# A change to a kernel

A Trainium2 kernel in raw Bass. Each change is traced through the code before it is run; then its result is given, and at the end why.

## The inputs

From the reference program:

~~~python
kernel_name = 'mk_recurrent_d1_jaxref_r4_5c8bf4'
~~~

The reference program's inputs, by name, type and shape:

~~~text
L0_attn_x: float32 [8, 512, 256]
L0_attn_W1q: float32 [256, 256]
L0_attn_b1q: float32 [256]
L0_attn_W2q: float32 [256, 256]
L0_attn_b2q: float32 [256]
L0_attn_W1k: float32 [256, 256]
L0_attn_b1k: float32 [256]
L0_attn_W2k: float32 [256, 256]
L0_attn_b2k: float32 [256]
L0_attn_W1v: float32 [256, 256]
L0_attn_b1v: float32 [256]
L0_attn_W2v: float32 [256, 256]
L0_attn_b2v: float32 [256]
L0_attn_ln_w: float32 [256]
L0_attn_ln_b: float32 [256]
L0_ffn_W1: float32 [1024, 256]
L0_ffn_b1: float32 [1024]
L0_ffn_W2: float32 [256, 1024]
L0_ffn_b2: float32 [256]
~~~

## The kernel

This version passes the check below. Parts that the changes do not touch are left out, as marked.

~~~python
import concourse.bass as bass
from concourse import mybir
from contextlib import ExitStack
FP32 = mybir.dt.float32
FP32R = mybir.dt.float32r
ALU = mybir.AluOpType
ACT = mybir.ActivationFunctionType
P = 128
B, T, C = 8, 512, 256
F = 4 * C
TT = T // P
CK = C // P
# ... lines 13 to 15 left out
FULL = (("hi", "hi"), ("lo", "hi"), ("hi", "lo"))
AT_L1, AT_K, AT_V, AT_F1, AT_D, AT_S, AT_Y0, AT_Y1, AT_O, AT_Y2 = 0, 6, 8, 10, 18, 19, 23, 24, 25, 29
FILLS, BANKS = 32, 8
AT_NONE = (30, 31)
ORDER = (2, 3, 0, 1, 4, 5)
AT_X0, AT_X1 = 2, 30
S_COLS = [T - j * P for j in range(TT)]
# ... lines 23 to 29 stand in the diff
        def sb(name, shape, dt=FP32):
            return ctx.enter_context(nc.sbuf_tensor(name, shape, dt))
        def sem(name):
            return ctx.enter_context(nc.semaphore(name))
        ident = sb("ident", [P, P])
        ones = sb("ones", [P, P])
# ... lines 36 to 39 left out
        row = sb("row", [P, 4, C])
        w = {"hi": sb("w_hi", [P, 5, CK, C], FP32R), "lo": sb("w_lo", [P, 5, CK, C], FP32R)}
        z_bias = sb("z_bias", [P, CK])
        d_weight = sb("d_weight", [P, CK])
# ... lines 44 to 46 left out
        abs_sum = sb("abs_sum", [P, 2])
        thr = sb("thr", [P, 2])
        neg_thr = sb("neg_thr", [P, 2])
        x_all = sb("x_all", [P, B, TT, C])
        xn = sb("xn", [P, TT, C])
# ... lines 52 to 54 left out
        v = {"hi": sb("v_hi", [P, TT, C], FP32R), "lo": sb("v_lo", [P, TT, C], FP32R)}
# ... lines 56 to 58 left out
        x_mean, x_rstd = x_norm[:, 0], x_norm[:, 1]
        x_var = sb("x_var", [P, TT])
        small = sb("small", [P, 48])
        eps, v_shift, o_ms = small[:, 0:1], small[:, 8:8 + CK + 1], small[:, 16:16 + TT]
# ... lines 63 to 65 left out
        x_norm_all = xn[:].rearrange("p t c -> p (t c)")
        x_mean_all, x_rstd_all = (x_norm_all.rearrange("q (p n t) -> q n t p", n=2, t=TT)[:, n] for n in range(2))
        xT = {"hi": sb("xT_hi", [P, CK, T], FP32R), "lo": sb("xT_lo", [P, CK, T], FP32R)}
        raw_qkv = sb("raw_qkv", [P, 6, CK, C])
        g = {"hi": sb("g_hi", [P, 6, T], FP32R), "lo": sb("g_lo", [P, 6, T], FP32R)}
        r = {"hi": sb("r_hi", [P, FT, T], FP32R), "lo": sb("r_lo", [P, FT, T], FP32R)}
        z = {"hi": sb("z_hi", [P, CK, T], FP32R), "lo": sb("z_lo", [P, CK, T], FP32R)}
        e32 = sb("e32", [P, T])
        e = {"hi": sb("e_hi", [P, T], FP32R), "lo": sb("e_lo", [P, T], FP32R)}
        d = sb("d", [P, TT])
        s32 = sb("s32", [P, sum(S_COLS)])
        s = {"hi": sb("s_hi", [P, sum(S_COLS)], FP32R), "lo": sb("s_lo", [P, sum(S_COLS)], FP32R)}
# ... lines 78 to 84 stand in the diff
        raw1 = x_all[:, RAW1:RAW1 + 2].rearrange("p a t c -> p (a t c)").rearrange("p (k f) -> p k f", k=CK)
        raw2 = x_all[:, RAW2:RAW2 + 2].rearrange("p a t c -> p (a t c)").rearrange("p (f c) -> p f c", f=FT)
        flags = s32[:]
        FQ = 5
# ... lines 89 to 102 stand in the diff
        x_stats_made, x_var_made, x_rstd_made, xn_made = (
            sem("x_stats_made"), sem("x_var_made"), sem("x_rstd_made"), sem("xn_made"))
        x0_stats_made, x0_var_made, x0_rstd_made = (
            [sem(f"{n}{h}") for h in range(2)] for n in ("x0_stats_made", "x0_var_made", "x0_rstd_made"))
        b2q_beside, wq_hi_made, wq_split, wv_hi_made, wv_split, bias_read, xn1_made = (
            sem("b2q_beside"), sem("wq_hi_made"), sem("wq_split"), sem("wv_hi_made"), sem("wv_split"),
            sem("bias_read"), sem("xn1_made"))
        less_made, more_made, w2_rest_quantized = sem("less_made"), sem("more_made"), sem("w2_rest_quantized")
        xT_summed, l1_summed, f1_summed, z_summed, d_summed, v_summed, y_summed, s_summed, o_summed = (
            sem(n) for n in ("xT_summed", "l1_summed", "f1_summed", "z_summed", "d_summed", "v_summed", "y_summed",
                             "s_summed", "o_summed"))
        l1_whole, f1_whole = sem("l1_whole"), sem("f1_whole")
        d_read, v_read, y_read, s_read, o_read = (
            sem(n) for n in ("d_read", "v_read", "y_read", "s_read", "o_read"))
        xT_loaded, x_norm_stored, x_norm_loaded = sem("xT_loaded"), sem("x_norm_stored"), sem("x_norm_loaded")
        xT_centred, xT_normalised = sem("xT_centred"), sem("xT_normalised")
        xT_hi_made, xT_split = sem("xT_hi_made"), sem("xT_split")
        g_split, r_split = sem("g_split"), sem("r_split")
        e_half, e_made, e_hi_made, e_split = sem("e_half"), sem("e_made"), sem("e_hi_made"), sem("e_split")
        z_hi_made, z_split = sem("z_hi_made"), sem("z_split")
        v_hi_made, v_split = sem("v_hi_made"), sem("v_split")
        s_hi_made, s_split = sem("s_hi_made"), sem("s_split")
        silu_made, s_made, s_gated = sem("silu_made"), sem("s_made"), sem("s_gated")
        v_shift_made, v_centred = sem("v_shift_made"), sem("v_centred")
        o_ms_made, o_var_made, o_rstd_made = sem("o_ms_made"), sem("o_var_made"), sem("o_rstd_made")
        out_made, stored = sem("out_made"), sem("stored")
# ... lines 129 to 132 left out
        def reading_of(at):
            if at in AT_NONE:
                at -= BANKS
            for first, fills, read, per_batch, before in STAGES:
                if first <= at < first + fills:
                    return read, per_batch, before + at - first + 1
        block = ctx.enter_context(nc.Block())
        @block.sync
        def _(sp):
            def load_x(b):
                sp.dma_start(x_all[:, b], x[b].rearrange("(t p) c -> p t c", p=P)).then_inc(x_loaded, 16)
# ... lines 144 to 158 stand in the diff
                sp.wait_ge(x_rstd_made, b)
                sp.dma_start(x_norm_rows[b], x_norm[:]).then_inc(x_norm_stored, 16)
                sp.wait_ge(x_norm_stored, 16 * b - 16)
                sp.dma_start(x_norm_all, x_norm_rows[b].rearrange("(o p) n t -> o (p n t)", o=1).broadcast_to((P, 2 * T))
                             ).then_inc(x_norm_loaded, 16)
            for b in range(2, RAW1):
                sp.wait_ge(x_loaded, 16 * b - 16)
                load_x(b)
            sp.wait_ge(w1_quantized, 2)
            sp.wait_ge(w2_quantized, 1)
            sp.wait_ge(w2_rest_quantized, 1)
            with sp.Fori(RAW1, B) as b:
                sp.wait_ge(x_loaded, 16 * b - 16)
                load_x(b)
            def store(b, t, tiles, ready):
                sp.wait_ge(out_made, ready)
                sp.dma_start(out[b, t * P:(t + tiles) * P].rearrange("(t p) c -> p t c", p=P),
                             x_all[:, b, t:t + tiles]).then_inc(stored, 16)
            sp.wait_ge(xT_summed, 2 * CK)
            with sp.Fori(1, B - 1) as i:
# ... lines 179 to 186 left out
            sp.wait_ge(stored, 16 * (2 * B + 1))
        @block.gpsimd
        def _(pool):
            nc.gpsimd.memset(ident[:], 0.0).then_inc(ident_zero, 1)
            nc.gpsimd.memset(neg_half[:], -0.5).then_inc(consts_made, 1)
            nc.gpsimd.memset(eps, EPS).then_inc(consts_made, 1)
# ... lines 193 to 199 stand in the diff
                                    pattern=[[1, P]], channel_multiplier=-1).then_inc(consts_made, 1)
# ... lines 201 to 207 stand in the diff
                nc.gpsimd.tensor_tensor(x_rstd[:, half], x_var[:, half], neg_half[:, half],
                                        ALU.pow).then_inc(x0_rstd_made[h], 1)
            pool.wait_ge(xn_made, TT)
            pool.wait_ge(qkv_loaded[0], 16)
            nc.gpsimd.tensor_copy(w["hi"][:, 0], raw_qkv[:, 0]).then_inc(wq_hi_made, 1)
# ... lines 213 to 233 stand in the diff
            nc.gpsimd.tensor_copy(w["hi"][:, 4], raw_qkv[:, 5]).then_inc(w2v_hi_made, 1)
# ... lines 235 to 240 stand in the diff
                nc.gpsimd.tensor_scalar(less, raw2[:, rest], neg_thr[:, 1:2], None, ALU.is_lt).then_inc(less_made, 1)
                nc.gpsimd.tensor_scalar(w2q[:, rest], raw2[:, rest], thr[:, 1:2], None, ALU.is_gt).then_inc(more_made, 1)
                pool.wait_ge(less_made, 1)
                pool.wait_ge(more_made, 1)
                nc.gpsimd.tensor_tensor(w2q[:, rest], w2q[:, rest].bitcast(FP32), less,
                                        ALU.subtract).then_inc(w2_rest_quantized, 1)
            def xT_centre(k):
                half = xT32[:, k].rearrange("q (t p) -> q t p", t=TT)
                nc.gpsimd.tensor_tensor(half, half, x_mean_all, ALU.subtract).then_inc(xT_centred, 1)
            def xT_scale(b, k):
                half = xT32[:, k].rearrange("q (t p) -> q t p", t=TT)
                pool.wait_ge(xT_centred, CK * (b - 2) + k + 1)
# ... lines 253 to 261 stand in the diff
                    for k in range(CK):
                        xT_centre(k)
                        xT_scale(i + 1, k)
                if not first:
                    pool.wait_ge(v_read, 2 * i + 2)
                    nc.gpsimd.tensor_tensor(v["hi"][:].rearrange("p t c -> p (t c)"), v32[:].rearrange("p t c -> p (t c)"),
                                            ones[:, 0:1].broadcast_to((P, TT * C)), ALU.mult).then_inc(v_hi_made, 1)
# ... lines 269 to 274 stand in the diff
                    nc.gpsimd.tensor_tensor(o_rstd[:, half], o_var[:, half], neg_half[:, half],
                                            ALU.pow).then_inc(o_rstd_made, 1)
                def offset(h):
                    half = slice(2 * h, 2 * h + 2)
                    pool.wait_ge(o_read, 4 * i + 2 * h + 2)
                    nc.gpsimd.tensor_tensor(gw[:, half], gw[:, half], row[:, ROW_LNB:ROW_LNB + 1].broadcast_to((P, 2, C)),
                                            ALU.add).then_inc(s_made, 1)
                o_rstd_of(0)
                if not last:
                    offset(0)
                o_rstd_of(1)
                if not last:
# ... lines 287 to 293 stand in the diff
            batch(B - 2, second_last=True)
            batch(B - 1, last=True)
        @block.scalar
# ... lines 297 to 303 stand in the diff
            nc.scalar.copy(w2q_raw[:, :, C], col[:, COL_B2:COL_B2 + CK]).then_inc(b2q_beside, 1)
# ... lines 305 to 317 stand in the diff
                                         accum_out=v_shift[:, k:k + 1]).then_inc(v_shift_made, 1)
            def xT_hi(b):
                act.wait_ge(f1_summed, 8 * b)
                for k in range(CK):
# ... lines 322 to 334 stand in the diff
                    b1 = col[:, COL_B1 + m:COL_B1 + m + 1]
                    pre = bank[(AT_L1 + p) % BANKS]
                    nc.scalar.activation(g["hi"][:, m], pre[:], ACT.Gelu, bias=b1)
# ... lines 338 to 345 stand in the diff
                for k in range(CK):
                    act.wait_ge(z_summed, 2 * i + k + 1)
                    nc.scalar.activation(z["hi"][:, k], bank[(AT_K + k) % BANKS][:], ACT.Identity,
                                         bias=z_bias[:, k:k + 1]).then_inc(z_hi_made, 1)
                for f in range(FT):
                    act.wait_ge(f1_summed, 8 * i + f + 1)
                    if first and f == 0:
                        act.wait_ge(abs2_summed, 1)
                    b1 = col[:, COL_F1 + f:COL_F1 + f + 1]
                    pre = bank[(AT_F1 + f) % BANKS]
                    nc.scalar.activation(r["hi"][:, f], pre[:], ACT.Relu, bias=b1)
                    nc.scalar.activation(pre[:], pre[:], ACT.Relu, bias=b1).then_inc(f1_whole, 1)
                if first:
                    act.wait_ge(v_read, 2)
                    nc.scalar.copy(v["hi"][:], v32[:]).then_inc(v_hi_made, 1)
                for j in range(TT):
                    act.wait_ge(s_read, 4 * i + j + 1)
                    at = slice(S_AT[j], S_AT[j] + S_COLS[j])
                    nc.scalar.copy(s["hi"][:, at], s32[:, at]).then_inc(s_hi_made, 1)
                if not (first or last):
                    xT_hi(i + 1)
                if first:
                    act.wait_ge(v_shift_made, CK + 1)
# ... lines 369 to 371 left out
                def squares(h):
                    half = slice(2 * h, 2 * h + 2)
                    for t in (2 * h, 2 * h + 1):
                        act.wait_ge(o_summed, 4 * i + t + 1)
                        nc.scalar.activation(o_square[:, t], bank[(AT_O + t) % BANKS][:, 0:C], ACT.Square, scale=C ** -0.5,
                                             accum_out=o_ms[:, t:t + 1]).then_inc(o_ms_made, 1)
                    act.wait_ge(o_ms_made, 4 * i + 2 * h + 2)
                    nc.scalar.activation(o_var[:, half], o_ms[:, half], ACT.Identity, bias=eps).then_inc(o_var_made, 1)
                def silu(t, tiles, ready):
                    act.wait_ge(y_read, ready)
                    nc.scalar.activation(y[:, t:t + tiles], y[:, t:t + tiles], ACT.Silu).then_inc(silu_made, 1)
# ... lines 383 to 385 left out
                if first:
                    for k in range(CK):
                        act.wait_ge(xT_summed, CK + k + 1)
                        nc.scalar.copy(xT["hi"][:, k], bank[(AT_X1 + k) % BANKS][:]).then_inc(xT_hi_made, 1)
# ... lines 390 to 396 left out
                batch(i)
            batch(B - 1, last=True)
            act.wait_ge(out_made, 2 * B + 1)
# ... lines 400 to 405 stand in the diff
                part, mean, var = part[:, :, tiles], mean[:, tiles], var[:, tiles]
                dve.wait_ge(steps, ready)
                nc.vector.tensor_tensor(part[:, 0], even_mean, odd_mean, ALU.add).then_inc(steps, 1)
                nc.vector.tensor_tensor(part[:, 1], even_mean, odd_mean, ALU.subtract).then_inc(steps, 1)
                nc.vector.scalar_tensor_tensor(part[:, 2], even_sq, C * EPS, odd_sq, ALU.add, ALU.add).then_inc(steps, 1)
                dve.wait_ge(steps, ready + 3)
                nc.vector.tensor_scalar(mean, part[:, 0], 0.5, None, ALU.mult).then_inc(steps, 1)
                nc.vector.scalar_tensor_tensor(part[:, 3], part[:, 1], 0.25, part[:, 1], ALU.mult, ALU.mult).then_inc(steps, 1)
                dve.wait_ge(steps, ready + 5)
                nc.vector.scalar_tensor_tensor(var, part[:, 2], 1.0 / C, part[:, 3], ALU.mult, ALU.add).then_inc(made, 1)
            def x_tile_statistics(b, t):
                nc.vector.bn_stats(x_stats[:, t], x_all[:, b, t]).then_inc(x_stats_made, 1)
            def x_moments(b):
                aggregate(x_stats, x_part, x_mean, x_var, x_stats_made, STEPS * (b - 1) + TT, x_var_made)
            def x_statistics(b, second=False):
                dve.wait_ge(x_loaded, 16 * b)
                if not second:
                    dve.wait_ge(xn1_made, TT)
# ... lines 424 to 427 left out
            def x_statistics0():
                for h in range(2):
                    dve.wait_ge(x0_loaded[h], 16)
                    for t in (2 * h, 2 * h + 1):
                        nc.vector.bn_stats(x_stats[:, t], x_all[:, 0, t]).then_inc(x0_stats_made[h], 1)
                    aggregate(x_stats, x_part, x_mean, x_var, x0_stats_made[h], 2, x0_var_made[h],
                              slice(2 * h, 2 * h + 2))
            def x_normalise0():
                for h in range(2):
                    dve.wait_ge(x0_rstd_made[h], 1)
                    for t in (2 * h, 2 * h + 1):
                        nc.vector.tensor_scalar(xn[:, t], x_all[:, 0, t], x_mean[:, t:t + 1], x_rstd[:, t:t + 1],
                                                ALU.subtract, ALU.mult).then_inc(xn_made, 1)
            def xT_lo(b, src):
                for k in range(CK):
                    dve.wait_ge(xT_hi_made, 2 * b + k + 1)
                    nc.vector.tensor_tensor(xT["lo"][:, k], src[k], xT["hi"][:, k].bitcast(FP32),
                                            ALU.subtract).then_inc(xT_split, 1)
            def thresholds(n):
                dve.wait_ge(gamma_summed, n + 1)
                nc.vector.tensor_scalar(thr[:, n:n + 1], GAMMA[n], 0.5 / (C * F), 0.5 * EPS,
                                        ALU.mult, ALU.add).then_inc(thr_made, 1)
                nc.vector.tensor_scalar(neg_thr[:, n:n + 1], GAMMA[n], -0.5 / (C * F), -0.5 * EPS,
                                        ALU.mult, ALU.add).then_inc(thr_made, 1)
            def quantise(raw, quant, n, scratch, done, flagged):
                nc.vector.tensor_scalar(scratch, raw, neg_thr[:, n:n + 1], None, ALU.is_lt).then_inc(flags_made, 1)
                dve.wait_ge(flags_made, flagged)
                nc.vector.scalar_tensor_tensor(quant, raw, thr[:, n:n + 1], scratch,
                                               ALU.is_gt, ALU.subtract).then_inc(done, 1)
            def quantise1(h):
                part = slice(h * (F // 2), (h + 1) * (F // 2))
                quantise(raw1[:, :, part], w1q[:, :, part], 0, flags[:, 0:F].rearrange("p (k f) -> p k f", k=CK),
                         w1_quantized, h + 1)
            def quantise2():
                dve.wait_ge(thr_made, 4)
                dve.wait_ge(w1_quantized, 2)
                quantise(raw2[:, 0:FQ], w2q[:, 0:FQ], 1, flags.rearrange("p (f c) -> p f c", c=C),
                         w2_quantized, 3)
            def split_weight(n, ready):
                dve.wait_ge(w_hi_made, ready)
                nc.vector.tensor_tensor(w["lo"][:, n], raw_qkv[:, n], w["hi"][:, n].bitcast(FP32),
                                        ALU.subtract).then_inc(w_split, 1)
            def fold_lo(n):
# ... lines 471 to 477 stand in the diff
            xT_lo(0, [bank[AT_X0 + k][:] for k in range(CK)])
            dve.wait_ge(biases_folded, 1)
# ... lines 480 to 533 stand in the diff
                        dve.wait_ge(v_centred, CK + 1)
                    nc.vector.tensor_tensor(v32[:, 2 * n:2 * n + 2],
# ... lines 536 to 541 stand in the diff
                    last_op = nc.vector.scalar_tensor_tensor(s32[:, S_AT[j]:S_AT[j] + P], src[:, 0:P], d[:, j:j + 1],
                                                             causal[:], ALU.add, ALU.mult)
                    if S_COLS[j] > P:
                        last_op = nc.vector.tensor_scalar(s32[:, S_AT[j] + P:S_AT[j] + S_COLS[j]], src[:, P:S_COLS[j]],
                                                          d[:, j:j + 1], INV_SCALE, ALU.add, ALU.mult)
                    last_op.then_inc(s_read, 1)
                def s_lo(j):
                    dve.wait_ge(s_hi_made, 4 * i + j + 1)
                    at = slice(S_AT[j], S_AT[j] + S_COLS[j])
                    nc.vector.tensor_tensor(s["lo"][:, at], s32[:, at], s["hi"][:, at].bitcast(FP32),
                                            ALU.subtract).then_inc(s_split, 1)
                def r_lo(f):
                    dve.wait_ge(f1_whole, 8 * i + f + 1)
                    nc.vector.tensor_tensor(r["lo"][:, f], bank[(AT_F1 + f) % BANKS][:], r["hi"][:, f].bitcast(FP32),
                                            ALU.subtract).then_inc(r_split, 1)
                inside = not (first or second_last or last)
                for f in range(FT):
                    r_lo(f)
                    if inside and f == 0:
                        dve.wait_ge(x_loaded, 16 * (i + 2))
                        dve.wait_ge(x_norm_stored, 16 * i)
                    if inside and f < TT:
# ... lines 564 to 572 stand in the diff
                    nc.vector.scalar_tensor_tensor(e32[:, at], bank[AT_D % BANKS][:, at], d_const[:, 0:1],
                                                   ident[:], ALU.add, ALU.mult, accum_out=d[:, t:t + 1]).then_inc(d_read, 1)
                dve.wait_ge(d_read, 4 * i + 4)
# ... lines 576 to 580 left out
                def o_scale(h):
                    dve.wait_ge(o_rstd_made, 2 * i + h + 1)
                    for t in (2 * h, 2 * h + 1):
                        nc.vector.scalar_tensor_tensor(gw[:, t], bank[(AT_O + t) % BANKS][:, 0:C], o_rstd[:, t:t + 1],
                                                       row[:, ROW_LNW], ALU.mult, ALU.mult).then_inc(o_read, 1)
                def y_bias(at, t, tiles, ready):
                    dve.wait_ge(y_summed, ready)
                    nc.vector.tensor_tensor(y[:, t:t + tiles],
                                            bank[at % BANKS][:, 0:tiles * C].rearrange("p (t c) -> p t c", t=tiles),
                                            row[:, ROW_F2:ROW_F2 + 1].broadcast_to((P, tiles, C)),
                                            ALU.add).then_inc(y_read, 1)
                def finish(t, tiles, n):
                    part = slice(t, t + tiles)
                    dve.wait_ge(s_made, 2 * i + (1 if t == 0 else 2))
                    dve.wait_ge(silu_made, 2 * i + n)
                    nc.vector.tensor_tensor(gw[:, part], gw[:, part], y[:, part], ALU.mult).then_inc(s_gated, 1)
                    dve.wait_ge(s_gated, 2 * i + n)
                    nc.vector.tensor_tensor(x_all[:, i, part], x_all[:, i, part], gw[:, part],
                                            ALU.add).then_inc(out_made, 1)
                if not last:
# ... lines 601 to 608 left out
                    if first:
                        xT_lo(1, [bank[(AT_X1 + k) % BANKS][:] for k in range(CK)])
# ... lines 611 to 614 left out
                else:
                    def offset(h):
                        half = slice(2 * h, 2 * h + 2)
                        dve.wait_ge(o_read, 4 * i + 2 * h + 2)
                        nc.vector.tensor_tensor(gw[:, half], gw[:, half],
                                                row[:, ROW_LNB:ROW_LNB + 1].broadcast_to((P, 2, C)),
                                                ALU.add).then_inc(s_made, 1)
# ... lines 622 to 637 left out
        def _(pe):
            def claim(i, at, first=False):
                read, per_batch, count = reading_of((at - BANKS) % FILLS)
                if at >= BANKS:
                    pe.wait_ge(read, per_batch * i + count)
# ... lines 643 to 659 stand in the diff
                        pe.wait_ge(*before_low)
                    last = nc.tensor.matmul(dst, a, b, start=(n == 0), stop=(n == len(pairs) - 1))
                return last
            w2qT, w2kT = w2q_raw, raw_qkv[:, 4]
            b2q, b2k = col[:, COL_B2:COL_B2 + CK], col[:, COL_B2 + CK:COL_B2 + 2 * CK]
# ... lines 665 to 674 stand in the diff
                pe.wait_ge(summed, 1)
                nc.tensor.matmul(GAMMA[n], ones[:], abs_sum[:, n:n + 1], start=True, stop=True).then_inc(gamma_summed, 1)
            def ffn_out(i, at, tiles):
                dst = claim(i, at)
                for n, t in enumerate(tiles):
                    last = split_product(dst[:, n * C:(n + 1) * C],
                                         [(r[part][:, f, t * P:(t + 1) * P], w2q[:, f])
                                          for part in ("lo", "hi") for f in range(FT)])
                last.then_inc(y_summed, 1)
            def batch(i, first=False, last=False):
                pe.wait_ge(xT_hi_made, 2 * i + 2)
                for p, m in enumerate(ORDER):
# ... lines 687 to 694 left out
                        pe.wait_ge(bias_read, 1)
                    dst = claim(i, AT_L1 + p, first)
                    h = slice((m % 2) * P, (m % 2 + 1) * P)
# ... lines 698 to 705 stand in the diff
                    h = slice(n * P, (n + 1) * P)
                    split_product(dst[:], [(w[a][:, 3, k, h], g[b][:, 2 + k])
# ... lines 708 to 714 stand in the diff
                    for t in (2 * n, 2 * n + 1):
                        done = split_product(dst[:, (t % 2) * C:(t % 2 + 1) * C],
# ... lines 717 to 727 stand in the diff
                    dst = claim(i, AT_F1 + f)
                    split_product(dst[:], [(w1q[:, k, f * P:(f + 1) * P], xT[part][:, k])
                                           for part in ("lo", "hi") for k in range(CK)]).then_inc(f1_summed, 1)
                if first:
                    pe.wait_ge(ones_rounded, 1)
                pe.wait_ge(e_split, i + 1)
                split_product(claim(i, AT_D)[:], [(ones_r[:], e[part][:]) for part in ("lo", "hi")]).then_inc(d_summed, 1)
                pe.wait_ge(z_split, 2 * i + 2)
                for j in range(TT):
                    dst = claim(i, AT_S + j)
                    split_product(dst[:, 0:S_COLS[j]], [(z[a][:, k, j * P:(j + 1) * P], g[b][:, k, j * P:T])
                                                        for a, b in FULL for k in range(CK)]).then_inc(s_summed, 1)
                def weighted_sums():
                    pe.wait_ge(v_split, i + 1)
                    for t in range(TT):
                        pe.wait_ge(s_split, 4 * i + t + 1)
                        dst = claim(i, AT_O + t)
                        split_product(dst[:, 0:C], [(s[a][:, S_AT[j] + (t - j) * P:S_AT[j] + (t - j + 1) * P], v[b][:, j])
                                                    for a, b in FULL for j in range(t + 1)]).then_inc(o_summed, 1)
                pe.wait_ge(r_split, 8 * i + 8)
                if first:
                    pe.wait_ge(w2_quantized, 1)
# ... lines 750 to 755 left out
                    weighted_sums()
                if first:
                    pe.wait_ge(s_read, TT)
# ... lines 759 to 768 stand in the diff
            batch(B - 1, last=True)
def kernel(**inputs):
    import numpy as np
# ... lines 772 to 786 left out
    arrays["rows"] = np.ascontiguousarray(np.stack(
# ... lines 788 to 792 left out
    gated_block(nc, aps["x"], aps["x_t"], x_norm_rows, [aps[n] for n in ("W1q", "W1k", "W1v", "W2q", "W2k", "W2v")],
                aps["w1t"], aps["w2t"], aps["cols"], aps["rows"], out)
    result = run_bass_kernel_spmd(nc, [{f"in_{n}": a for n, a in arrays.items()}], core_ids=[0])
    return result.results[0]["out"]
~~~

## The check

Each version is built for the chip and then run in the instruction-level simulator with its race detector on. The run must end, and the outputs must be finite and agree with the reference within bounds. A version can fail by a data race, a semaphore race, a deadlock, NaN or inf, wrong values, a read of memory that it has not written, or a refusal by the build. The simulator fills memory that was never written with NaN and refuses most reads of bytes that still belong to an earlier tile.

## Change 1, to the kernel above

~~~diff
--- before.py
+++ after.py
@@ -23,7 +23,7 @@
 S_AT = [sum(S_COLS[:j]) for j in range(TT)]
 COL_B1, COL_B2, COL_F1 = 0, 6, 10
 ROW_B2V, ROW_F2, ROW_LNW, ROW_LNB = range(4)
-WARM_UP = 9
+WARM_UP = 18
 def gated_block(nc, x, x_t, x_norm_rows, w_qkv, w1t, w2t, cols, rows, out):
     ctx = ExitStack()
     with ctx:
@@ -78,7 +78,7 @@
         w2q_raw = sb("w2q_raw", [P, CK, C + 1])
         o_square = sb("o_square", [P, TT, C])
         bank = [ctx.enter_context(nc.psum_tensor(f"bank{n}", [P, T], FP32)) for n in range(BANKS)]
-        GAMMA = (bank[3][:, 0:1], bank[3][:, 1:2])
+        GAMMA = (bank[6][:, 2 * P + 1:2 * P + 2], bank[5][:, 0:1])
         FOLD = (bank[6], bank[7])
         FOLD_Z, FOLD_D = bank[5][:, 0:CK], bank[5][:, CK:CK + 1]
         RAW1, RAW2 = B - 4, B - 2
@@ -89,14 +89,15 @@
         less = gw[:, 0:FT - FQ]
         abs_out = r["lo"][:, 0:4].rearrange("p a t -> p (a t)")
         x0_loaded = [sem(f"x0_loaded{h}") for h in range(2)]
-        x_loaded, cols_loaded, rows_loaded = sem("x_loaded"), sem("cols_loaded"), sem("rows_loaded")
+        x_loaded, cols_loaded, rows_loaded, b2v_loaded = sem("x_loaded"), sem("cols_loaded"), sem("rows_loaded"), sem("b2v_loaded")
         qkv_loaded = [sem(f"qkv_loaded{n}") for n in range(6)]
         raw1_loaded, raw2_loaded = sem("raw1_loaded"), sem("raw2_loaded")
-        ident_zero, consts_made, causal_filled = sem("ident_zero"), sem("consts_made"), sem("causal_filled")
+        ident_zero, consts_made, causal_filled, ones_made = sem("ident_zero"), sem("consts_made"), sem("causal_filled"), sem("ones_made")
         ones_rounded = sem("ones_rounded")
         w_hi_made, w_split, w2v_hi_made, w2v_split = (
             sem("w_hi_made"), sem("w_split"), sem("w2v_hi_made"), sem("w2v_split"))
-        folded, biases_folded, fold_hi_made, fold_read = sem("folded"), sem("biases_folded"), sem("fold_hi_made"), sem("fold_read")
+        folded, biases_folded, fold_hi_made, fold_read, d_weight_made = (
+            sem("folded"), sem("biases_folded"), sem("fold_hi_made"), sem("fold_read"), sem("d_weight_made"))
         abs1_summed, abs2_summed, gamma_summed, thr_made = sem("abs1_summed"), sem("abs2_summed"), sem("gamma_summed"), sem("thr_made")
         gelu_loaded = sem("gelu_loaded")
         flags_made, w1_quantized, w2_quantized = sem("flags_made"), sem("w1_quantized"), sem("w2_quantized")
@@ -144,15 +145,17 @@
             def load_square(n):
                 sp.dma_start(raw_qkv[:, n], w_qkv[n].rearrange("(k p) c -> p k c", p=P)).then_inc(qkv_loaded[n], 16)
             sp.dma_start(x_all[:, 0, 0:2], x[0, 0:2 * P].rearrange("(t p) c -> p t c", p=P)).then_inc(x0_loaded[0], 16)
+            load_square(1)
             sp.dma_start(w2q_raw[:, :, 0:C], w_qkv[3].rearrange("(k p) c -> p k c", p=P)).then_inc(qkv_loaded[3], 16)
-            load_square(1)
+            load_square(0)
             load_square(4)
-            load_square(0)
             load_x(1)
-            load_square(2)
             load_square(5)
             sp.dma_start(raw1, w1t.rearrange("(k p) f -> p k f", p=P)).then_inc(raw1_loaded, 16)
+            load_square(2)
             sp.dma_start(raw2, w2t.rearrange("(f p) c -> p f c", p=P)).then_inc(raw2_loaded, 16)
+            sp.dma_start(row[:, ROW_F2:], rows[ROW_F2:].rearrange("(o r) c -> o r c", o=1).broadcast_to((P, 3, C))
+                         ).then_inc(rows_loaded, 16)
             def load_xT(b):
                 sp.dma_start(xT32, x_t[b].rearrange("(k p) t -> p k t", p=P)).then_inc(xT_loaded, 16)
             def spread_x_norm(b):
@@ -193,7 +196,6 @@
             pool.wait_ge(ident_zero, 1)
             nc.gpsimd.affine_select(out=ident[:], in_=ident[:], compare_op=ALU.not_equal, fill=1.0, base=0,
                                     pattern=[[-1, P]], channel_multiplier=1).then_inc(consts_made, 1)
-            nc.gpsimd.memset(ones[:], 1.0).then_inc(consts_made, 1)
             nc.gpsimd.memset(causal[:], INV_SCALE).then_inc(causal_filled, 1)
             pool.wait_ge(causal_filled, 1)
             nc.gpsimd.affine_select(out=causal[:], in_=causal[:], compare_op=ALU.is_ge, fill=0.0, base=0,
@@ -201,7 +203,8 @@
             def x_rstd_of(b):
                 pool.wait_ge(x_var_made, b)
                 nc.gpsimd.tensor_tensor(x_rstd, x_var[:], neg_half[:], ALU.pow).then_inc(x_rstd_made, 1)
-            pool.wait_ge(consts_made, 5)
+            pool.wait_ge(consts_made, 4)
+            pool.wait_ge(ones_made, 1)
             for h in range(2):
                 half = slice(2 * h, 2 * h + 2)
                 pool.wait_ge(x0_var_made[h], 1)
@@ -213,21 +216,16 @@
             pool.wait_ge(wq_hi_made, 1)
             nc.gpsimd.tensor_tensor(w["lo"][:, 0], raw_qkv[:, 0], w["hi"][:, 0].bitcast(FP32),
                                     ALU.subtract).then_inc(wq_split, 1)
+            pool.wait_ge(v_shift_made, CK + 1)
+            for k in range(CK):
+                nc.gpsimd.tensor_scalar(raw_qkv[:, 5, k], raw_qkv[:, 5, k], v_shift[:, k:k + 1], None,
+                                        ALU.add).then_inc(v_centred, 1)
+            x_rstd_of(1)
             pool.wait_ge(qkv_loaded[2], 16)
             nc.gpsimd.tensor_copy(w["hi"][:, 2], raw_qkv[:, 2]).then_inc(wv_hi_made, 1)
             pool.wait_ge(wv_hi_made, 1)
             nc.gpsimd.tensor_tensor(w["lo"][:, 2], raw_qkv[:, 2], w["hi"][:, 2].bitcast(FP32),
                                     ALU.subtract).then_inc(wv_split, 1)
-            x_rstd_of(1)
-            pool.wait_ge(x_rstd_made, 1)
-            pool.wait_ge(xT_summed, CK)
-            for t in range(TT):
-                nc.gpsimd.tensor_scalar(xn[:, t], x_all[:, 1, t], x_mean[:, t:t + 1], x_rstd[:, t:t + 1],
-                                        ALU.subtract, ALU.mult).then_inc(xn1_made, 1)
-            pool.wait_ge(v_shift_made, CK + 1)
-            for k in range(CK):
-                nc.gpsimd.tensor_scalar(raw_qkv[:, 5, k], raw_qkv[:, 5, k], v_shift[:, k:k + 1], None,
-                                        ALU.add).then_inc(v_centred, 1)
             nc.gpsimd.tensor_scalar(row[:, ROW_B2V], row[:, ROW_B2V], v_shift[:, CK:CK + 1], None,
                                     ALU.add).then_inc(v_centred, 1)
             pool.wait_ge(v_centred, CK + 1)
@@ -235,6 +233,9 @@
             pool.wait_ge(w2v_hi_made, 1)
             nc.gpsimd.tensor_tensor(w["lo"][:, 4], raw_qkv[:, 5], w["hi"][:, 4].bitcast(FP32),
                                     ALU.subtract).then_inc(w2v_split, 1)
+            def xn1_tile(t):
+                nc.gpsimd.tensor_scalar(xn[:, t], x_all[:, 1, t], x_mean[:, t:t + 1], x_rstd[:, t:t + 1],
+                                        ALU.subtract, ALU.mult).then_inc(xn1_made, 1)
             def quantise_rest():
                 rest = slice(FQ, FT)
                 pool.wait_ge(thr_made, 4)
@@ -253,9 +254,15 @@
                 nc.gpsimd.tensor_tensor(half, half, x_rstd_all, ALU.mult).then_inc(xT_normalised, 1)
             def batch(i, first=False, second_last=False, last=False):
                 if first:
-                    pool.wait_ge(w1_quantized, 2)
+                    pool.wait_ge(x_rstd_made, 1)
+                    pool.wait_ge(xT_summed, CK)
+                    pool.wait_ge(w1_quantized, 1)
+                    xn1_tile(0)
+                    xn1_tile(1)
+                    pool.wait_ge(w2_quantized, 1)
                     quantise_rest()
-                    pool.wait_ge(w2_quantized, 1)
+                    xn1_tile(2)
+                    xn1_tile(3)
                 elif not last:
                     pool.wait_ge(xT_loaded, 16 * i)
                     pool.wait_ge(x_norm_loaded, 16 * i)
@@ -269,6 +276,8 @@
                 pool.wait_ge(v_hi_made, i + 1)
                 nc.gpsimd.tensor_tensor(v["lo"][:], v32[:], v["hi"][:].bitcast(FP32),
                                         ALU.subtract).then_inc(v_split, 1)
+                if first:
+                    pool.wait_ge(rows_loaded, 16)
                 def o_rstd_of(h):
                     half = slice(2 * h, 2 * h + 2)
                     pool.wait_ge(o_var_made, 2 * i + h + 1)
@@ -287,7 +296,6 @@
                     offset(1)
                     if not second_last:
                         x_rstd_of(i + 2)
-            pool.wait_ge(rows_loaded, 16)
             batch(0, first=True)
             with pool.Fori(1, B - 2) as i:
                 batch(i)
@@ -297,7 +305,10 @@
         def _(act):
             act.dma_start(x_all[:, 0, 2:4], x[0, 2 * P:T].rearrange("(t p) c -> p t c", p=P)).then_inc(x0_loaded[1], 16)
             act.dma_start(col[:], cols).then_inc(cols_loaded, 16)
-            act.wait_ge(consts_made, 5)
+            act.dma_start(row[:, ROW_B2V:ROW_F2], rows[ROW_B2V:ROW_F2].rearrange("(o r) c -> o r c", o=1).broadcast_to((P, 1, C))
+                          ).then_inc(b2v_loaded, 16)
+            act.wait_ge(consts_made, 4)
+            act.wait_ge(ones_made, 1)
             nc.scalar.activation(v_shift[:, 0:1], eps, ACT.Gelu).then_inc(gelu_loaded, 1)
             nc.scalar.copy(ones_r[:], ones[:]).then_inc(ones_rounded, 1)
             act.wait_ge(cols_loaded, 16)
@@ -305,13 +316,18 @@
             def weight_hi(n, raw):
                 act.wait_ge(qkv_loaded[raw], 16)
                 nc.scalar.copy(w["hi"][:, n], raw_qkv[:, raw]).then_inc(w_hi_made, 1)
+            def abs_sum1():
+                act.wait_ge(raw1_loaded, 16)
+                nc.scalar.activation(abs_out, raw1.rearrange("p a b -> p (a b)"), ACT.Abs,
+                                     accum_out=abs_sum[:, 0:1]).then_inc(abs1_summed, 1)
             def abs_sum2():
                 act.wait_ge(raw2_loaded, 16)
+                act.wait_ge(abs1_summed, 1)
                 nc.scalar.activation(abs_out, raw2.rearrange("p a b -> p (a b)"), ACT.Abs,
                                      accum_out=abs_sum[:, 1:2]).then_inc(abs2_summed, 1)
             def v_shifts():
                 act.wait_ge(qkv_loaded[5], 16)
-                act.wait_ge(rows_loaded, 16)
+                act.wait_ge(b2v_loaded, 16)
                 act.wait_ge(gelu_loaded, 1)
                 for k, src in enumerate([raw_qkv[:, 5, 0], raw_qkv[:, 5, 1], row[:, ROW_B2V]]):
                     nc.scalar.activation(o_square[:, k], src, ACT.Identity, scale=-1.0 / C,
@@ -322,13 +338,13 @@
                     act.wait_ge(xT_normalised, CK * (b - 2) + k + 1)
                     nc.scalar.copy(xT["hi"][:, k], xT32[:, k]).then_inc(xT_hi_made, 1)
             weight_hi(1, 1)
-            act.dma_start(row[:], rows.rearrange("(o r) c -> o r c", o=1).broadcast_to((P, 4, C))).then_inc(rows_loaded, 16)
             for k in range(CK):
                 act.wait_ge(xT_summed, k + 1)
                 nc.scalar.copy(xT["hi"][:, k], bank[AT_X0 + k][:]).then_inc(xT_hi_made, 1)
             def fold_hi(n):
                 act.wait_ge(folded, n + 1)
                 nc.scalar.copy(w["hi"][:, 3, n], FOLD[n][:, 0:C]).then_inc(fold_hi_made, 1)
+            v_shifts()
             def batch(i, first=False, last=False):
                 for p, m in enumerate(ORDER):
                     act.wait_ge(l1_summed, 6 * i + p + 1)
@@ -338,8 +354,8 @@
                     nc.scalar.activation(pre[:], pre[:], ACT.Gelu, bias=b1).then_inc(l1_whole, 1)
                     if first and p < CK:
                         fold_hi(p)
-                    if first and p == 1:
-                        v_shifts()
+                    if first and p == 0:
+                        abs_sum1()
                 if first:
                     abs_sum2()
                     act.wait_ge(bias_read, 1)
@@ -400,6 +416,7 @@
             act.dma_start(out[B - 1, 3 * P:T], x_all[:, B - 1, 3]).then_inc(stored, 16)
         @block.vector
         def _(dve):
+            nc.vector.memset(ones[:], 1.0).then_inc(ones_made, 1)
             STEPS = TT + 5
             def aggregate(stats, part, mean, var, steps, ready, made, tiles=slice(0, TT)):
                 even_mean, even_sq, odd_mean, odd_sq = (stats[:, tiles, n] for n in (1, 2, 4, 5))
@@ -471,7 +488,9 @@
                 dve.wait_ge(fold_hi_made, n + 1)
                 nc.vector.tensor_tensor(w["lo"][:, 3, n], FOLD[n][:, 0:C], w["hi"][:, 3, n].bitcast(FP32),
                                         ALU.subtract).then_inc(fold_read, 1)
-                nc.vector.tensor_copy(d_weight[:, n:n + 1], FOLD[n][:, C:C + 1]).then_inc(fold_read, 1)
+            def key_weight(n):
+                dve.wait_ge(folded, n + 1)
+                nc.vector.tensor_copy(d_weight[:, n:n + 1], FOLD[n][:, C:C + 1]).then_inc(d_weight_made, 1)
             x_statistics0()
             x_normalise0()
             split_weight(1, 1)
@@ -480,54 +499,55 @@
             nc.vector.tensor_copy(z_bias[:], FOLD_Z)
             nc.vector.tensor_copy(d_const[:], FOLD_D).then_inc(bias_read, 1)
             x_statistics(1, second=True)
-            dve.wait_ge(rows_loaded, 16)
-            dve.wait_ge(cols_loaded, 16)
             def batch(i, first=False, second_last=False, last=False):
                 def g_lo(p):
                     m = ORDER[p]
                     dve.wait_ge(l1_whole, 6 * i + p + 1)
                     nc.vector.tensor_tensor(g["lo"][:, m], bank[(AT_L1 + p) % BANKS][:], g["hi"][:, m].bitcast(FP32),
                                             ALU.subtract).then_inc(g_split, 1)
+                def e_sum():
+                    dve.wait_ge(e_made, i + 1)
+                    nc.vector.tensor_copy(e["hi"][:], e32[:]).then_inc(e_hi_made, 1)
+                    dve.wait_ge(e_hi_made, i + 1)
+                    nc.vector.tensor_tensor(e["lo"][:], e32[:], e["hi"][:].bitcast(FP32), ALU.subtract).then_inc(e_split, 1)
+                if first:
+                    key_weight(0)
+                    dve.wait_ge(d_weight_made, 1)
                 dve.wait_ge(l1_whole, 6 * i + 1)
-                if first:
-                    fold_lo(0)
-                    dve.wait_ge(fold_read, CK)
                 nc.vector.tensor_scalar(e32[:], bank[AT_L1 % BANKS][:], d_weight[:, 0:1], None,
                                         ALU.mult).then_inc(e_half, 1)
                 g_lo(0)
+                if first:
+                    fold_lo(0)
+                    key_weight(1)
+                    dve.wait_ge(d_weight_made, CK)
                 dve.wait_ge(l1_whole, 6 * i + 2)
                 dve.wait_ge(e_half, i + 1)
-                if first:
-                    fold_lo(1)
-                    dve.wait_ge(fold_read, 2 * CK)
                 nc.vector.scalar_tensor_tensor(e32[:], bank[(AT_L1 + 1) % BANKS][:], d_weight[:, 1:2], e32[:],
                                                ALU.mult, ALU.add).then_inc(e_made, 1)
                 g_lo(1)
                 if first:
-                    dve.wait_ge(raw1_loaded, 16)
-                    nc.vector.tensor_reduce(abs_sum[:, 0:1], raw1.rearrange("p a b -> p (a b)"), mybir.AxisListType.X,
-                                            ALU.add, apply_absolute_value=True).then_inc(abs1_summed, 1)
+                    fold_lo(1)
+                    thresholds(0)
+                    dve.wait_ge(thr_made, 2)
+                    quantise1(0)
                 g_lo(2)
                 g_lo(3)
                 g_lo(4)
                 g_lo(5)
-                dve.wait_ge(e_made, i + 1)
-                nc.vector.tensor_copy(e["hi"][:], e32[:]).then_inc(e_hi_made, 1)
-                dve.wait_ge(e_hi_made, i + 1)
-                nc.vector.tensor_tensor(e["lo"][:], e32[:], e["hi"][:].bitcast(FP32), ALU.subtract).then_inc(e_split, 1)
-                if first:
-                    thresholds(0)
-                    dve.wait_ge(thr_made, 2)
-                    quantise1(0)
+                if first:
+                    dve.wait_ge(w1_quantized, 1)
+                    quantise1(1)
+                    dve.wait_ge(w1_quantized, 2)
+                    thresholds(1)
+                    quantise2()
+                    dve.wait_ge(w2_quantized, 1)
+                else:
+                    e_sum()
                 for k in range(CK):
                     dve.wait_ge(z_hi_made, 2 * i + k + 1)
                     nc.vector.scalar_tensor_tensor(z["lo"][:, k], bank[(AT_K + k) % BANKS][:], z_bias[:, k:k + 1],
                                                    z["hi"][:, k].bitcast(FP32), ALU.add, ALU.subtract).then_inc(z_split, 1)
-                if first:
-                    thresholds(1)
-                    dve.wait_ge(w1_quantized, 1)
-                    quantise1(1)
-                    dve.wait_ge(w1_quantized, 2)
                 for n in range(2):
                     dve.wait_ge(v_summed, 2 * i + n + 1)
                     if first and n == 0:
@@ -536,6 +556,9 @@
                                             bank[(AT_V + n) % BANKS][:].rearrange("p (t c) -> p t c", t=2),
                                             row[:, ROW_B2V:ROW_B2V + 1].broadcast_to((P, 2, C)),
                                             ALU.add).then_inc(v_read, 1)
+                if first:
+                    e_sum()
+                    dve.wait_ge(rows_loaded, 16)
                 def s_scale(j):
                     dve.wait_ge(s_summed, 4 * i + j + 1)
                     src = bank[(AT_S + j) % BANKS]
@@ -564,9 +587,6 @@
                         x_tile_statistics(i + 2, f)
                     if inside and f == TT:
                         x_moments(i + 2)
-                if first:
-                    quantise2()
-                    dve.wait_ge(w2_quantized, 1)
                 dve.wait_ge(d_summed, i + 1)
                 for t in range(TT):
                     at = slice(t * P, (t + 1) * P)
@@ -643,17 +663,18 @@
                 elif not first:
                     pe.wait_ge(read, per_batch * (i - 1) + count)
                 return bank[at % BANKS]
-            def transpose_x(made, at):
-                for t in range(TT):
+            def transpose_x(made, at, tiles=range(TT)):
+                for t in tiles:
                     pe.wait_ge(made, t + 1)
                     for k in range(CK):
                         last = nc.tensor.transpose(bank[(at + k) % BANKS][:, t * P:(t + 1) * P],
                                                    xn[:, t, k * P:(k + 1) * P], ident[:])
                         if t == TT - 1:
                             last.then_inc(xT_summed, 1)
-            pe.wait_ge(consts_made, 5)
+            pe.wait_ge(ones_made, 1)
             for _ in range(WARM_UP):
-                nc.tensor.matmul(bank[7][:, 0:P], ones[:], ident[:], start=True, stop=True)
+                nc.tensor.matmul(bank[7][:, 0:P], ones[:], ones[:], start=True, stop=True)
+            pe.wait_ge(consts_made, 4)
             def split_product(dst, pairs, before_low=None):
                 for n, (a, b) in enumerate(pairs):
                     if before_low and n == len(pairs) - CK:
@@ -665,10 +686,10 @@
             def fold_weights(n):
                 split_product(FOLD[n][:, 0:C + 1], [(w2kT[:, k, n * P:(n + 1) * P], w2qT[:, k])
                                                     for k in range(CK)]).then_inc(folded, 1)
-            def fold_biases():
-                for n in range(CK):
-                    split_product(FOLD_Z[:, n:n + 1], [(w2qT[:, k, n * P:(n + 1) * P], b2k[:, k:k + 1])
-                                                       for k in range(CK)])
+            def fold_z_bias(n):
+                split_product(FOLD_Z[:, n:n + 1], [(w2qT[:, k, n * P:(n + 1) * P], b2k[:, k:k + 1])
+                                                   for k in range(CK)])
+            def fold_d_bias():
                 split_product(FOLD_D, [(b2q[:, k:k + 1].broadcast_to((P, P)), b2k[:, k:k + 1])
                                        for k in range(CK)]).then_inc(biases_folded, 1)
             def sum_partitions(n, summed):
@@ -698,8 +719,14 @@
                     split_product(dst[:], [(w[a][:, m // 2, k, h], xT[b][:, k])
                                            for a, b in FULL for k in range(CK)],
                                   (xT_split, 2 * i + 2) if p == 0 else None).then_inc(l1_summed, 1)
-                if first:
-                    pe.wait_ge(fold_read, 2 * CK)
+                    if first and p == 2:
+                        pe.wait_ge(fold_read, 1)
+                        pe.wait_ge(d_weight_made, 1)
+                        sum_partitions(0, abs1_summed)
+                if first:
+                    pe.wait_ge(fold_read, CK)
+                    pe.wait_ge(d_weight_made, CK)
+                    pe.wait_ge(thr_made, 2)
                 pe.wait_ge(g_split, 6 * i + 2)
                 for n in range(CK):
                     dst = claim(i, AT_K + n, first)
@@ -708,7 +735,6 @@
                                            for a, b in FULL for k in range(CK)]).then_inc(z_summed, 1)
                 pe.wait_ge(g_split, 6 * i + 6)
                 if first:
-                    sum_partitions(0, abs1_summed)
                     pe.wait_ge(w2v_split, 1)
                 for n in range(2):
                     dst = claim(i, AT_V + n)
@@ -717,11 +743,10 @@
                                              [(g[a][:, 4 + k, t * P:(t + 1) * P], w[b][:, 4, k])
                                               for a, b in FULL for k in range(CK)])
                     done.then_inc(v_summed, 1)
-                if first:
-                    pe.wait_ge(thr_made, 2)
-                    sum_partitions(1, abs2_summed)
+                    if first and n == 0:
+                        sum_partitions(1, abs2_summed)
                 for f in range(FT):
-                    if first and f == 1:
+                    if first and f == 3:
                         pe.wait_ge(thr_made, 4)
                     if first and f % (FT // 2) == 0:
                         pe.wait_ge(w1_quantized, 2 * f // FT + 1)
@@ -759,10 +784,13 @@
                     pe.wait_ge(y_read, 1)
                     transpose_x(xn1_made, AT_X1)
                 ffn_out(i, AT_Y2, (3,))
+            transpose_x(xn_made, AT_X0, (0, 1))
             pe.wait_ge(qkv_loaded[3], 16)
             pe.wait_ge(cols_loaded, 16)
-            fold_biases()
-            transpose_x(xn_made, AT_X0)
+            fold_z_bias(0)
+            transpose_x(xn_made, AT_X0, (2, 3))
+            fold_z_bias(1)
+            fold_d_bias()
             batch(0, first=True)
             with pe.Fori(1, B - 1) as i:
                 batch(i)
~~~

### Trace

1. The hunks, in order.
 - WARM_UP 9 to 18. GAMMA leaves bank 3 for bank 6 column 257 and bank 5 column 0.
 - New semaphores: b2v_loaded, ones_made, d_weight_made.
 - SP load order changes. Row 0 of `row` is loaded from ACT, rows 1 to 3 from SP.
 - `ones` is filled by DVE, so the consts_made target is 4.
 - Pool: v centring moves up, xn1 tiles move into batch 0, and quantise_rest waits on w2_quantized.
 - ACT: abs_sum1 is new, abs_sum2 gains a wait, v_shifts precedes batch 0.
 - DVE: the key weights split off fold_lo; thresholds, quantise1, quantise2 and e_sum move; two waits go.
 - PE: `ones` by `ones` warm-up, split transposes and bias folds, GAMMA sums moved, thr_made waits moved.

2. Constants. The remaining consts_made increments are neg_half, eps, ident and causal, which makes 4. `ones` has its one writer in `nc.vector.memset(ones[:], 1.0).then_inc(ones_made, 1)`. PE, ACT and Pool each wait for ones_made 1 before use. PE waits for consts_made 4 before its first transpose reads ident. The 18 warm-up matmuls write bank 7 columns 0 to 127, and FOLD[1] overwrites them later on the same PE queue. Closed.

3. Rows. `row[:, ROW_B2V:ROW_F2]` is row 0 and `row[:, ROW_F2:]` is rows 1 to 3; the broadcasts are 1 and 3 rows, so the shapes match. v_shifts reads row 0 after b2v_loaded 16. Pool rewrites row 0 after v_shift_made 3, which implies that load. DVE reads row 0 after v_centred 3. Rows 1 to 3 are read by DVE and Pool after their new rows_loaded 16 waits. DVE lost its cols_loaded wait, but no printed DVE line reads `col`; biases_folded also carries PE's cols wait.

4. PE start. Transposes of tiles 0 and 1, fold_z_bias(0), tiles 2 and 3, fold_z_bias(1), fold_d_bias. Only t = 3 increments xT_summed, once per k, giving 2 as before. Bank 5 gets columns 0, 1 and 2. Does a later start flag spoil an earlier column? The Trainium skill's PSUM page says that it clears bits and not data, and each group is complete by then. biases_folded rides the last matmul, and matmuls complete in program order.

5. GAMMA[0]. FOLD[0] covers bank 6 columns 0 to 256, and 2P+1 = 257 is free. PE writes it after p = 2, having waited for fold_read 1 and d_weight_made 1. fold_lo(0) itself waited for fold_hi_made 1, so the ACT read and both DVE reads of bank 6 are over. thresholds(0) reads it after gamma_summed 1. PE waits for thr_made 2 before K uses banks 6 and 7, and for fold_read 2 and d_weight_made 2. Counts agree: one increment per call now.

6. GAMMA[1]. Bank 5 held L1 p = 5, and PE passed g_split 6 before V. The sum goes out after V n = 0. The next writer of bank 5 is F1 with f = 3 (13 mod 8 = 5), and `if first and f == 3` waits for thr_made 4. F1 f = 0, 1, 2 take banks 2, 3, 4, so they need no such wait.

7. Raw weights. DVE no longer waits for raw1_loaded. ACT's abs_sum1 does, then abs1_summed, gamma_summed 1, and thresholds(0) waits for that before quantise1(0). raw2 follows the same chain. abs_out is 4 x 512 = 2048 elements, equal to raw1's 2 x 1024; abs_sum2 waits for abs1_summed before rewriting it. DVE's r_lo writes r["lo"] only after f1_whole, behind ACT's abs2_summed wait.

8. Flags in s32. quantise1(0) raises flags_made to 1, quantise1(1) to 2, quantise2 to 3, matching the flagged arguments. Each reuse waits: w1_quantized 1, then 2. s_scale comes after `dve.wait_ge(w2_quantized, 1)`. The scratch is 5 x 256 = 1280 columns, and s32 has 512+384+256+128 = 1280.

9. Cycles in batch 0. DVE stands at thresholds(1) before z_lo and v. Does PE need either first? K needs g_split 2 and thr_made 2. V n = 0 claims bank 0 on L1's reader and waits for w2v_split from Pool. Pool needs v_shift_made 3, which ACT gives before batch 0, plus x_var_made 1, given before DVE's batch 0. abs2_summed needs ACT to finish L1 and load raw2. Nothing waits on z_split or v_read there, so gamma_summed 2 arrives. f = 4 needs z_split and f = 6 needs v_read, both reached after quantise2. e_split is needed only after F1. The p = 2 sum needs folded 1; the fold calls in batch are left out, so their exact place is not settled here.

10. Pool. w["hi"][:, 2] now follows the centring, which needs loads and v_shifts only. xn1_tile waits for x_rstd_made 1 and xT_summed 2 before overwriting xn; x_mean is not rewritten until xn1_made 4. Its wait on w1_quantized 1 and w2_quantized 1 depends on DVE steps that do not need xn1. quantise_rest still waits for thr_made 4.

11. e_sum and e32. In batch 0 e_sum runs after v_read, with e_made 1 waited. The d step that rewrites e32 comes later on DVE, behind d_summed, which needs e_split 1.

12. key_weight. DVE reads `FOLD[n][:, C:C + 1]` after `dve.wait_ge(folded, n + 1)` alone. ACT's fold_hi(n) reads columns 0 to 255 of the same bank after the same count. Formerly DVE was behind fold_hi_made. Is this a conflict? The bytes are disjoint and both only read, so no value can be stale. The Trainium skill's PSUM page, however, says that two engines reading one bank and quadrant together collide on the chip. Would they overlap? ACT reaches fold_hi(0) after two Gelus of p = 0, while DVE's key_weight(0) stands before its l1_whole 1 wait. If folded 1 precedes l1_summed 1, the one-column copy is probably long over. If folding comes later, both start together. For n = 1, DVE is behind fold_lo(0) and hence fold_hi(0), while ACT does p = 1's Gelus before fold_hi(1). The overlap is possible by the semaphores, but it involves no write.

13. Weighing. All writes moved by the change have closing waits. The riskiest new access is key_weight's read beside fold_hi. The PE overwrite after it is closed by d_weight_made and fold_read; the read against read is not ordered, and it fails only if the detector counts two readers of one bank. The likelier forecast is a pass, with a bank conflict as the main alternative.

Verdict before the run: it passes the check (chance of passing: 62 in 100).

### Result

The version failed with a data race.

~~~text
PsumBankConflict: PSUM bank conflict (core 0): DVE READ(bank6) and the earlier Activation READ(bank6) both use PSUM bank 6, partitions 0-31, and nothing orders them: the earlier instruction is Activation instruction #15 and engine DVE is only synchronized with Activation instructions through #9.
Prior Instruction I-333 : ACT TensorCopy wait:S[folded]>=1 out=[dt.float32r@w_hi_set+1536:[[2560, 128], [1, 256]]] in=[dt.float32@bank6_set:[[512, 128], [1, 256]]]  update:S[fold_hi_made]++1
Current Instruction I-700 : DVE TensorCopy wait:S[folded]>=1 out=[dt.float32@d_weight_set:[[2, 128], [1, 1]]] in=[dt.float32@bank6_set+256:[[512, 128], [1, 1]]]  update:S[d_weight_made]++1
~~~

## Trying a fix

Step 12 found this: I-700 is `key_weight(0)`, I-333 is `fold_hi(0)`; both wait only for `folded` 1, and both read bank 6. DVE's knowledge stops at Activation #9, before #15. `fold_hi` must follow `d_weight_made`; that keeps the key read early and covers bank 7 too.

~~~diff
--- before.py
+++ after.py
@@ -344,4 +344,5 @@
             def fold_hi(n):
                 act.wait_ge(folded, n + 1)
+                act.wait_ge(d_weight_made, n + 1)
                 nc.scalar.copy(w["hi"][:, 3, n], FOLD[n][:, 0:C]).then_inc(fold_hi_made, 1)
             v_shifts()
~~~

Each `fold_hi(n)` now starts after the DVE read of its bank, and `fold_lo(n)` still follows `fold_hi_made`. The new risk is a cycle. `key_weight(0)` needs only folding and earlier DVE work; `key_weight(1)` needs `l1_whole` 1 and `fold_hi_made` 1, both given before ACT's second wait. The counts 1 and 2 rise in DVE order. A second fault among the moved steps or left-out fold calls remains possible, but a pass is likelier. Chance of passing: 82 in 100.

The patched version passed the check.

The run confirms that both bank reads are now ordered; it was not made on a chip. The patch cures the fault, since `d_weight_made` puts `fold_hi` behind the copy for banks 6 and 7. The early key read stays. Given up is the overlap: `fold_hi(0)`, and with it `abs_sum1` and the Gelus of p = 1 on ACT's queue, now wait for DVE's earlier work. The printed code shows no other such pair. The fold calls on PE and part of `x_statistics` are left out, so only the run shows that the new wait closes no cycle.

## Why change 1 failed

The deciding rule is in the message and in the Trainium skill's PSUM page: two engines on one bank and quadrant need an order, even for disjoint columns and even when both only read. Before the change the copy stood in `fold_lo`, behind `dve.wait_ge(fold_hi_made, n + 1)`.

On a chip, an actual overlap raises `PSUM_COLLISION`, and the page measured wrong data in colliding reads by ACT and DVE. Whether these two meet depends on timing (not run).

The trace in hindsight. Step 12 found the pair and cited the rule, then softened it: "The overlap is possible by the semaphores, but it involves no write". Step 13 made the failure depend on whether "the detector counts two readers of one bank". The cited page says that read against read collides, and the check includes a race detector, so an unordered pair was enough.

Step 12 also leaned on timing: if folding came first, the one-column copy was "probably long over". The message records the opposite order, with ACT's read as the earlier instruction. Timing orders nothing for a detector that goes by semaphores.

The printed code pointed to it: between `x_statistics(1, second=True)` and `key_weight(0)` no printed DVE line waits for `fold_hi_made` or a later ACT increment. The message's #9 against #15 settles what the left-out lines could have held. Step 13's "All writes moved by the change have closing waits" was the wrong measure, since the faulty access is a read. The bank, count and scratch sums of steps 5, 6 and 8 hold on a recount.

To carry over. When a PSUM access is moved or loses a wait, check it against every other engine's access to that bank and quadrant, reads and disjoint columns included. A producer semaphore that both readers wait on does not order the two readers.
